# A change to a kernel

A Trainium2 kernel in raw Bass. Each change is traced through the code before it is run; then its result is given, and at the end why.

## The inputs

From the reference program:

~~~python
kernel_name = 'mk_flamingo_gated_d2_seqx_r8_4687a1'
~~~

The reference program's inputs, by name, type and shape:

~~~text
x: float32 [4, 256, 128]
ctx_1024: float32 [4, 512, 128]
g_xattn: float32 [2]
g_ffn: float32 [2]
L0_xattn_Wq: float32 [128, 128]
L0_xattn_bq: float32 [128]
L0_xattn_Wkv: float32 [256, 128]
L0_xattn_bkv: float32 [256]
L0_xattn_q_gamma: float32 [8]
L0_xattn_q_beta: float32 [8]
L0_xattn_k_gamma: float32 [8]
L0_xattn_k_beta: float32 [8]
L0_xattn_Wproj: float32 [128, 128]
L0_xattn_bproj: float32 [128]
L0_ffn_gate_w: float32 [8, 128]
L0_ffn_w_gate: float32 [512, 128]
L0_ffn_w_up: float32 [512, 128]
L0_ffn_w_down: float32 [128, 512]
L0_ffn_A1: float32 [8, 16, 128]
L0_ffn_B1: float32 [8, 512, 16]
L0_ffn_A3: float32 [8, 16, 128]
L0_ffn_B3: float32 [8, 512, 16]
L0_ffn_A2: float32 [8, 16, 512]
L0_ffn_B2: float32 [8, 128, 16]
L1_xattn_ln_m_g: float32 [128]
L1_xattn_ln_m_b: float32 [128]
L1_xattn_ln_l_g: float32 [128]
L1_xattn_ln_l_b: float32 [128]
L1_xattn_Wq: float32 [128, 1024]
L1_xattn_Wkv: float32 [128, 2048]
L1_xattn_Wout: float32 [1024, 128]
L1_ffn_gate_w: float32 [128, 8]
L1_ffn_gate_b: float32 [8]
L1_ffn_W1: float32 [8, 128, 512]
L1_ffn_b1: float32 [8, 512]
L1_ffn_W2: float32 [8, 512, 128]
L1_ffn_b2: float32 [8, 128]
~~~

## The kernel

This version passes the check below. Parts that the changes do not touch are left out, as marked.

~~~python
from contextlib import ExitStack
import concourse.bass as bass
from concourse import mybir
F32 = mybir.dt.float32
F32R = mybir.dt.float32r
BF16 = mybir.dt.bfloat16
I32 = mybir.dt.int32
U32 = mybir.dt.uint32
ALU = mybir.AluOpType
ACT = mybir.ActivationFunctionType
AX = mybir.AxisListType.X
P = 128
BANK = 512
SBUF_END = 229368
EPS = 1e-5
RSQRT_MAGIC = 0x5F3759DF
class Signal:
    def __init__(self, sem, per):
        self.sem, self.per = sem, per
    def after(self, unit, k):
        return unit * self.per + k
class Area:
    def __init__(self, nc, at, end):
        self.nc, self.at, self.end = nc, at, end
    def take(self, name, shape, dtype=F32):
        n = 2 if dtype == BF16 else 4
        for d in shape[1:]:
            n *= d
        at = (self.at + 31) // 32 * 32
        self.at = at + n
        assert self.at <= self.end, (name, self.at, self.end)
        return self.nc.alloc_sbuf_tensor_at(name, shape, dtype, offset=at)
def flamingo(nc, t_in, out):
    x_d, ctx_d = t_in["x"], t_in["ctx_1024"]
    B, NQ, D = x_d.shape
    NC_ = ctx_d.shape[1]
    TQ, TC = NQ // P, NC_ // P
    TK = TC + TQ
    NK = NC_ + NQ
    H = 16
    D0 = D // H
    D1 = t_in["L1_xattn_Wq"].shape[1] // H
    E, R = t_in["L0_ffn_A1"].shape[:2]
    F = t_in["L0_ffn_w_gate"].shape[0]
    FC = F // P
# ... lines 46 to 48 left out
    QUAD = 4
    MAXROW = 3 * D0
    NQUAD = H // QUAD
    NPAIR = H // 2
    V0W = D0 + 1
    V0C = H * V0W + 32 - V0W
    AQ = B * NQUAD
    PR0 = 8
    SLOTS = 4
    G1 = B * NPAIR
# ... lines 59 to 61 left out
    with ExitStack() as ctx:
        def sb(name, shape, dt=F32):
            return ctx.enter_context(nc.sbuf_tensor(name, shape, dt))
        def signal(name, per=1):
            return Signal(ctx.enter_context(nc.semaphore(name)), per)
        ident = sb("ident", [P, P])
        cen = sb("cen", [P, P])
        blk16 = sb("blk16", [P, H])
        rmask = sb("rmask", [P, QUAD])
        identb = sb("identb", [P, P], BF16)
# ... lines 72 to 78 stand in the diff
        gcols = sb("gcols", [P, 6])
        gate0 = sb("gate0", [P, E])
        b1 = sb("b1", [P, F])
        b2 = sb("b2", [P, P])
        gate1 = sb("gate1", [P, E])
        gate1_b = sb("gate1_b", [E, 1])
        lncols = sb("lncols", [P, 4])
        gates_raw = sb("gates_raw", [P, 4])
        gates = sb("gates", [P, 4])
        G_X0, G_X1, G_F0, G_F1 = (gates[:, i:i + 1] for i in range(4))
        xr = sb("xr", [P, B * TQ, P])
        ctx_all = sb("ctx_all", [P, B * TC, P])
# ... lines 91 to 98 stand in the diff
        topf = sb("topf", [P, TQ, 8])
        wsel = sb("wsel", [P, 2, 4, TQ])
        sm = sb("sm", [E, 4])
        scratch = sb("scratch", [P, 2])
        wt = sb("wt", [P, 2 * FC * E * P // (2 * P) , P])
# ... lines 104 to 107 left out
        area = Area(nc, AT, SBUF_END)
# ... lines 109 to 119 left out
        qst = area.take("qst", [P, 2, NQ], F32R)
        q4 = area.take("q4", [P, SLOTS, QUAD, NQ], F32R)
        v0 = area.take("v0", [P, B, TC, V0C])
# ... lines 123 to 133 stand in the diff
        early = Area(nc, area.at - 4 * P * (NT + 5) - 4 * 4 * TC * NQ, area.at - 4 * P * (NT + 5))
        xn0 = early.take("xn0", [P, B, TQ, P])
        sq = early.take("sq", [P, 2, NK])
        kqc = temps.take("kqc", [P, B, NK])
        kf = temps.take("kf", [P, 2, NK])
        rexp = temps.take("rexp", [P, 2, TK, P])
        area = Area(nc, AT, AT + 2 * KQ_BYTES)
# ... lines 141 to 151 left out
        area = Area(nc, AT + 2 * KQ_BYTES, SBUF_END)
# ... lines 153 to 156 left out
        wout = area.take("wout", [P, NPAIR, P])
# ... lines 158 to 160 left out
        at_kqh = area.at
        kqh = area.take("kqh", [P, KS, NK + NQ], F32R)
        kql = area.take("kql", [P, KS, NK + NQ], F32R)
        at_kv = area.at
# ... lines 165 to 167 left out
        cn = area.take("cn", [P, TC, P])
        xnC = area.take("xnC", [P, TQ, P])
# ... lines 170 to 175 left out
        w1 = area.take("w1", [P, E, F])
        xnD = area.take("xnD", [P, 2, TQ, P])
        xTD = area.take("xTD", [P, 2, NQ])
        probT = area.take("probT", [P, NQ])
        maskp = area.take("maskp", [P, 2, TQ, P])
        area = Area(nc, AT, AT + 2 * KQ_BYTES)
        v1 = area.take("v1", [P, TK, H * D1])
        p1 = area.take("p1", [P, 2, 3, 2 * BANK])
        area = Area(nc, AT, AT + 2 * KQ_BYTES)
        hid1 = area.take("hid1", [P, FC, NQ])
        hid1_h = area.take("hid1_h", [P, FC, NQ], F32R)
# ... lines 187 to 197 stand in the diff
            return ps[:, i * BANK:(i + n) * BANK]
        def tok(a, t):
# ... lines 200 to 208 left out
        s_first, s_bias, s_raw, s_small, s_rawkv, s_w1, s_w2 = (
            signal(n) for n in ("s_first", "s_bias", "s_raw", "s_small", "s_rawkv", "s_w1", "s_w2"))
        s_x = [signal(f"s_x{b}") for b in range(B)]
        s_ctx = [signal(f"s_ctx{b}") for b in range(B)]
# ... lines 213 to 234 left out
        d_zm, e_zT, a_zT, e_z, d_xB = (signal(n) for n in ("d_zm", "e_zT", "a_zT", "e_z", "d_xB"))
        a_whigh, g_wlow = signal("a_whigh"), signal("g_wlow")
        d_cn, a_kvc, d_kvc = (signal(n) for n in ("d_cn", "a_kvc", "d_kvc"))
        d_xnC, a_kvl, d_kvl = (signal(n) for n in ("d_xnC", "a_kvl", "d_kvl"))
        e_x, d_xt, a_vX = signal("e_x"), signal("d_xt"), signal("a_vX")
        a_kqH, d_kql = signal("a_kqH", 2), signal("d_kql", 2)
# ... lines 241 to 243 left out
        e_st1, a_exp1 = signal("e_st1", 3), signal("a_exp1", 3)
        g_acc, g_fold = signal("g_acc", 2), signal("g_fold")
        e_pv1, e_den1, d_o1 = signal("e_pv1", 2), signal("e_den1"), signal("d_o1")
        d_xC = signal("d_xC")
        d_xnD, e_xTD, a_xTD, e_lgD, d_smax, a_sm, d_prob, e_pT, d_mask, d_maskb, e_mb, d_xm, e_mT, a_mT, e_b2, a_b2 = (
# ... lines 249 to 255 stand in the diff
        x_v = x_d.rearrange("b (t p) d -> b p t d", p=P)
        ctx_v = ctx_d.rearrange("b (t p) d -> b p t d", p=P)
        out_v = out.rearrange("b (t p) d -> b p t d", p=P)
        def x_of(b):
            return xr[:, TQ * b:TQ * (b + 1), :]
        def ctx_of(b):
            return ctx_all[:, TC * b:TC * (b + 1), :]
# ... lines 263 to 311 left out
        def x_freed(use):
            if use[0] == "proj":
                return d_kql.sem, d_kql.after(use[1], use[2] + 1)
            if use[0] == "v":
                return a_vX.sem, VX_AT[use] + 1
            return d_xt.sem, XT_AT[use] + 1
# ... lines 318 to 400 left out
        def _(pool):
# ... lines 402 to 429 left out
            for kind, slot in ((0, 0), (0, 1), (1, 2), (2, 0), (2, 2), (3, 1)):
                to = emat[:, kind, :, :].rearrange("p v (r s d) -> p v r s d", r=QUAD, s=4)[:, :, :, slot, :]
# ... lines 432 to 442 left out
            def rest(b):
                pool.wait_ge(a_kfh.sem, b + 1)
                pool.tensor_tensor(kfl[:, b, :], kf[:, b % 2, :], kfh[:, b, :], ALU.subtract).then_inc(g_kfl.sem, 1)
# ... lines 446 to 461 left out
            pool.tensor_tensor(wkv_l[:, 0, :, :], raw_kv[:, 0, :, :], wkv_h[:, 0, :, :],
                               ALU.subtract).then_inc(g_wlow.sem, 1)
            pool.wait_ge(a_whigh.sem, 2)
            pool.tensor_tensor(wkv_l[:, 1, :, :], raw_kv[:, 1, :, :], wkv_h[:, 1, :, :],
                               ALU.subtract).then_inc(g_wlow.sem, 1)
            pool.wait_ge(a_whigh.sem, 3)
            pool.tensor_tensor(wq_l[:, :, :], raw_q[:, :, :], wq_h[:, :, :], ALU.subtract).then_inc(g_wlow.sem, 1)
            pool.memset(max_cols[:, :, :, :], 0.0).then_inc(g_cols.sem, 1)
            for g in range(G1):
# ... lines 471 to 474 left out
                pool.tensor_tensor(acc1[:, :], p1[:, s, 0, :], p1[:, s, 1, :], ALU.add).then_inc(g_acc.sem, 1)
                pool.wait_ge(a_exp1.sem, a_exp1.after(g, 3))
                pool.wait_ge(g_acc.sem, g_acc.after(g, 1))
                pool.tensor_tensor(acc1[:, :], acc1[:, :], p1[:, s, 2, :], ALU.add).then_inc(g_acc.sem, 1)
                pool.wait_ge(g_acc.sem, g_acc.after(g, 2))
                if g >= 2:
                    pool.wait_ge(e_den1.sem, g - 1)
# ... lines 482 to 494 stand in the diff
                return act.activation(to, of, ACT.Copy)
            def ident_of(to, of, bias, scale=1.0):
                return act.activation(to, of, ACT.Identity, bias=bias, scale=scale)
# ... lines 498 to 506 left out
            for to, of in bias:
                act.dma_start(to, of).then_inc(s_bias.sem, 16)
            act.wait_ge(e_wT.sem, 1)
            copy(wt0[:, :, :].rearrange("p n d -> p (n d)"), bank(6)).then_inc(a_wT.sem, 1)
            act.wait_ge(e_wT.sem, 2)
            copy(bcols[:, :], bank(7)[:, BANK - 2:BANK]).then_inc(a_wT.sem, 1)
            act.wait_ge(a_wT.sem, 2)
            def prep_context(b):
                act.wait_ge(e_ctxT.sem, b + 1)
                copy(ctxT[:, b, :], bank(2 + b % 2)).then_inc(a_ctxT.sem, 1)
            def prep_tokens(n):
                act.wait_ge(e_xT0.sem, n + 1)
                copy(xT0[:, 2 * n:2 * n + 2, :].rearrange("p b q -> p (b q)"), bank(QUERY_BANK[n])).then_inc(a_xT0.sem, 1)
# ... lines 520 to 614 left out
            for q in range(AQ + 1):
                turning = q >= NQUAD + 1 and q % NQUAD == 1
                ahead = q + SLOTS - 1 < AQ
# ... lines 618 to 686 left out
            def values_out(b, half, t):
                to = v1[:, t, half * BANK:(half + 1) * BANK]
# ... lines 689 to 725 left out
            def routed(i):
                act.wait_ge(e_xTD.sem, i + 1)
                copy(xTD[:, i % 2, :], bank(HEAD_BANK[i])[:, 0:NQ]).then_inc(a_xTD.sem, 1)
            def softmax(i):
                act.wait_ge(d_smax.sem, i + 1)
                act.activation(probT[0:E, :], probT[0:E, :], ACT.Exp, bias=sm[:, 1:2],
                               accum_out=sm[:, 2:3]).then_inc(a_sm.sem, 1)
            def mask_out(i):
                act.wait_ge(e_mT.sem, i + 1)
                copy(maskT[:, i % 2, :], bank(HEAD_BANK[i])[:, 0:NQ]).then_inc(a_mT.sem, 1)
            def bias_out(i):
# ... lines 737 to 739 left out
                copy(sel[:, :, E, :], bank(7)[:, 0:NQ].rearrange("p (t d) -> p t d", t=TQ)).then_inc(a_b2.sem, 1)
            for g in range(G1):
# ... lines 742 to 763 left out
                if g == G1 - 3:
                    softmax(0)
                if g >= G1 - FC:
# ... lines 767 to 789 stand in the diff
        @block.vector
        def _(dve):
            count = [0]
            def step(ins):
                count[0] += 1
                ins.then_inc(d_step.sem, 1)
            def own():
                dve.wait_ge(d_step.sem, count[0])
            def own_first():
                own()
                step(dve.memset(scratch[:, 0:1], 0.0))
            def then(ins):
                step(ins)
                own()
# ... lines 804 to 823 left out
            def moments_of(of, tiles):
                for t in range(tiles):
                    step(dve.bn_stats(stats[:, t, :], of[:, t, :]))
                own_first()
                for t in range(tiles):
                    step(dve.bn_aggr(moments[:, t, :], stats[:, t, :]))
                own()
            def normalise(to, of, tiles, r):
                for t in range(tiles):
                    ins = dve.tensor_scalar(to[:, t, :], of[:, t, :], moments[:, t, 0:1], r[:, t:t + 1],
                                            ALU.subtract, ALU.mult)
                    if t < tiles - 1:
                        step(ins)
                return ins
            def layernorm(to, of, tiles=TQ, twice=False):
                own()
                moments_of(of, tiles)
                vh, y, tmp = (a[:, 0:tiles] for a in rs_small)
                var = moments[:, 0:tiles, 1]
                if twice:
                    then(dve.tensor_scalar(vh, var, -0.5 * (1.0 + EPS), -0.5 * EPS * EPS, ALU.mult, ALU.add))
                else:
                    then(dve.tensor_scalar(vh, var, EPS, -0.5, ALU.add, ALU.mult))
                rsqrt(vh, y, tmp, columns=tiles <= 2)
                return normalise(to, of, tiles, y)
# ... lines 849 to 852 left out
            def norm_x(n):
# ... lines 854 to 856 left out
                tiles = 2 * TQ
                x, to = xr[:, n * tiles:(n + 1) * tiles, :], xn0[:, 2 * n:2 * n + 2, :, :].rearrange("p b t d -> p (b t) d")
                moments_of(x, tiles)
                vh, y, tmp = (a[:, 0:tiles] for a in rs_small)
# ... lines 861 to 870 left out
            def scale0(n):
                dve.wait_ge(e_var.sem, n + 1)
                vh, y, tmp = (a[:, :] for a in rs_wide)
# ... lines 874 to 900 left out
            dve.tensor_reduce(rmask[:, :], ident[:, :].rearrange("p (r c) -> p r c", r=QUAD), AX,
                              ALU.add).then_inc(d_cols.sem, 1)
# ... lines 903 to 919 left out
            def divide0(q):
# ... lines 921 to 926 left out
                to = o0_tok[:, b % 2, :, :].rearrange("p t (r v d) -> p t r v d", r=QUAD, v=NQUAD)[:, :, :, v, :]
                dve.tensor_tensor(to, o[:, :, :, 0:D0],
                                  rden0[:, :, :].rearrange("p t (r o) -> p t r o", o=1)
                                  .to_broadcast([P, TQ, QUAD, D0]), ALU.mult).then_inc(d_out0.sem, 1)
            def residual0(b):
# ... lines 932 to 935 left out
                then(dve.scalar_tensor_tensor(out=x, in0=wide(bproj0[:, :], TQ, P), scalar=G_X0, in1=x,
                                              op0=ALU.mult, op1=ALU.add))
                dve.wait_ge(e_proj.sem, b + 1)
                dve.scalar_tensor_tensor(out=x, in0=halves(bank(7)[:, 0:NQ]), scalar=G_X0, in1=x, op0=ALU.mult,
                                         op1=ALU.add).then_inc(d_xA.sem, 1)
# ... lines 941 to 946 stand in the diff
                if ahead:
                    for n in range(4):
# ... lines 949 to 951 left out
                if ahead:
                    row_max0(q + 2, 4)
                    row_max0(q + 2, 5)
                if ahead:
                    row_max0(q + 2, 6)
# ... lines 957 to 962 stand in the diff
                if i >= 2:
                    dve.wait_ge(e_xTB.sem, i - 1)
                layernorm(xnB[:, i % 2, :, :], x_of(i)).then_inc(d_xnB.sem, 1)
            def top8():
                own_first()
# ... lines 968 to 974 left out
            def route0(i):
# ... lines 976 to 980 left out
                dve.tensor_tensor(wsel[:, k, 0, :], top[:, :, 1], top[:, :, 0], ALU.subtract).then_inc(d_gap.sem, 1)
# ... lines 982 to 1023 left out
            def down0(i):
# ... lines 1025 to 1043 left out
                dve.tensor_tensor(zm[:, 0, :, :], zm[:, 0, :, :], zm[:, 1, :, :], ALU.add).then_inc(d_zm.sem, 1)
                then(dve.scalar_tensor_tensor(out=x_of(i), in0=dsum[:, :, :], scalar=G_F0, in1=x_of(i),
                                              op0=ALU.mult, op1=ALU.add))
            def residual_b(i):
                dve.wait_ge(e_z.sem, i + 1)
                dve.scalar_tensor_tensor(out=x_of(i), in0=halves(bank(5)[:, 0:NQ]), scalar=G_F0, in1=x_of(i),
                                         op0=ALU.mult, op1=ALU.add).then_inc(d_xB.sem, 1)
# ... lines 1051 to 1054 left out
            def half_rsqrt(vh, y, t, half):
                if half == 0:
                    then(dve.tensor_scalar(t.bitcast(I32), vh.bitcast(I32), 1, None, ALU.arith_shift_right))
                    then(dve.tensor_scalar(y.bitcast(I32), t.bitcast(I32), -1.0,
                                           float(RSQRT_MAGIC - (1 << 22) - (1 << 30)), ALU.mult, ALU.add))
                for n in range(1 + half):
# ... lines 1061 to 1101 stand in the diff
                    dve.wait_ge(e_x.sem, X_AT["proj", NPAIR * (n - 1) - 1, 1] + 1)
                dve.tensor_scalar(kv_t[:, 0:NC_], bank(7), lncols[:, 0:1], lncols[:, 1:2],
                                  ALU.mult, ALU.add).then_inc(d_xt.sem, 1)
            def context_low(n):
                dve.wait_ge(*x_freed(("ctx", n)))
                dve.wait_ge(a_kvc.sem, n + 1)
                dve.tensor_tensor(kv_l[:, n % 2, 0:NC_], kv_t[:, 0:NC_], kv_h[:, n % 2, 0:NC_],
                                  ALU.subtract).then_inc(d_kvc.sem, 1)
# ... lines 1110 to 1116 stand in the diff
                                  lncols[:, 3:4], ALU.mult, ALU.add).then_inc(d_xt.sem, 1)
            def latents_low(n):
                dve.wait_ge(*x_freed(("lat", n)))
                dve.wait_ge(a_kvl.sem, n + 1)
                dve.tensor_tensor(kv_l[:, n % 2, NC_:NK], kv_t[:, NC_:NK], kv_h[:, n % 2, NC_:NK],
                                  ALU.subtract).then_inc(d_kvl.sem, 1)
            def proj_low(g, half):
                dve.wait_ge(a_kqH.sem, a_kqH.after(g, half + 1))
                at = slice(half * BANK, (half + 1) * BANK)
                dve.tensor_tensor(kql[:, g % KS, at], bank(X_BANK.get(("proj", g, half), 7)), kqh[:, g % KS, at],
                                  ALU.subtract).then_inc(d_kql.sem, 1)
            def row_max1(g, part):
                dve.wait_ge(e_max1.sem, e_max1.after(g, part + 1))
# ... lines 1130 to 1144 left out
            def divide1(g):
                dve.wait_ge(e_den1.sem, g + 1)
                if g >= OS:
                    dve.wait_ge(e_x.sem, X_AT["wout", (g - OS) // NPAIR] + 1)
# ... lines 1149 to 1151 left out
            def residual_c(b):
                dve.wait_ge(e_x.sem, X_AT["wout", b] + 1)
                dve.scalar_tensor_tensor(out=x_of(b), in0=halves(bank(7)[:, 0:NQ]), scalar=G_X1, in1=x_of(b),
                                         op0=ALU.mult, op1=ALU.add).then_inc(d_xt.sem, 1)
            for i in range(B):
# ... lines 1157 to 1168 left out
                    lora0(i + 1)
                if i == B - 1:
                    proj_low(0, 0)
# ... lines 1172 to 1192 stand in the diff
                then(dve.tensor_scalar(probT[0:E, :], bank(HEAD_BANK[i])[0:E, NQ:2 * NQ], gate1_b[:, :], None, ALU.add))
                then(dve.tensor_reduce(sm[:, 0:1], probT[0:E, :], AX, ALU.max))
                dve.tensor_scalar(sm[:, 1:2], sm[:, 0:1], -1.0, None, ALU.mult).then_inc(d_smax.sem, 1)
            def probs1(i):
                dve.wait_ge(a_sm.sem, i + 1)
                own()
                then(dve.reciprocal(sm[:, 3:4], sm[:, 2:3]))
                dve.tensor_scalar(probT[0:E, :], probT[0:E, :], sm[:, 3:4], None, ALU.mult).then_inc(d_prob.sem, 1)
# ... lines 1201 to 1211 left out
            def wide_masks1(i):
                k = i % 2
                if i >= 2:
                    dve.wait_ge(e_mb.sem, 2 * (i - 1))
                own()
                for t in range(TQ):
                    ins = dve.tensor_scalar(maskb[:, k, t, :, :].rearrange("p e d -> p (e d)"),
                                            iota_ed[:, :, :].rearrange("p e d -> p (e d)"), topf[:, t, 0:1], None,
                                            ALU.is_equal)
                    if t < TQ - 1:
                        step(ins)
                ins.then_inc(d_maskb.sem, 1)
            def masked(i, n):
# ... lines 1225 to 1233 stand in the diff
                dve.wait_ge(e_out1.sem, e_out1.after(i, m + 1))
                if m == 0:
# ... lines 1236 to 1238 left out
                dve.tensor_tensor(sel[:, t, 4 * n:4 * n + 4, :], bank(2 + n).rearrange("p (e d) -> p e d", d=P),
                                  maskp[:, k, t, 4 * n:4 * n + 4].rearrange("p (e o) -> p e o", o=1)
                                  .to_broadcast([P, 4, P]), ALU.mult).then_inc(d_sel.sem, 1)
            def summed1(i, t):
                dve.wait_ge(d_sel.sem, d_sel.after(i, 2 * t + 2))
                dve.wait_ge(a_b2.sem, i + 1)
                dve.tensor_reduce(ysum[:, t, :], sel[:, t, :, :].rearrange("p e d -> p d e"), AX,
                                  ALU.add).then_inc(d_y.sem, 1)
            def residual_d(i):
                dve.wait_ge(d_y.sem, d_y.after(i, 2))
                dve.scalar_tensor_tensor(out=x_of(i), in0=ysum[:, :, :], scalar=G_F1, in1=x_of(i),
# ... lines 1250 to 1292 stand in the diff
            dve.wait_ge(g_cols.sem, 1)
            proj_low(1, 0)
# ... lines 1295 to 1300 left out
            for g in range(G1):
# ... lines 1302 to 1319 left out
                if g + 1 < G1:
                    row_max1(g + 1, 2)
# ... lines 1322 to 1357 stand in the diff
        def _(pe):
            def mm(o, lhsT, rhs, start=True, stop=True):
                return pe.matmul(o, lhsT, rhs, start=start, stop=stop)
# ... lines 1361 to 1369 left out
            def context_turn0(b):
                pe.wait_ge(s_ctx[b].sem, 16)
                if b >= 2:
                    pe.wait_ge(a_ctxT.sem, b - 1)
                transpose_tiles(bank(2 + b % 2), ctx_of(b), TC).then_inc(e_ctxT.sem, 1)
# ... lines 1375 to 1379 left out
            def keys0(b):
                pe.wait_ge(a_ctxT.sem, b + 1)
                mm(bank(KEY_BANK[b]), wt0[:, 1, :], ctxT[:, b, :]).then_inc(e_k0.sem, 1)
# ... lines 1383 to 1393 left out
            def prep_var(n):
# ... lines 1395 to 1398 left out
                for lo, hi in ((0, TC), (TC, TK)):
                    for b in (2 * n, 2 * n + 1):
# ... lines 1401 to 1404 left out
                        for t in range(lo, hi):
                            at = (TK * b + t) * H
# ... lines 1407 to 1566 left out
            for q in range(AQ + 1):
                turning = q >= NQUAD + 1 and q % NQUAD == 1
                ahead = q + 2 < AQ
# ... lines 1570 to 1741 left out
            def scores1(g, u):
# ... lines 1743 to 1751 left out
                for k in (2 * u, 2 * u + 1):
                    o = [bank(2 * (n % 2) + j)[:, (k % 2) * NQ:(k % 2 + 1) * NQ] for j in range(2)]
                    at = slice(k * P, (k + 1) * P)
# ... lines 1755 to 1836 left out
            def turned_in1(i):
                pe.wait_ge(d_xnD.sem, i + 1)
                if i == 0:
                    pe.wait_ge(d_kql.sem, d_kql.after(G1, 0))
                if i == 1:
                    pe.wait_ge(d_o1.sem, G1)
                if i >= 2:
                    pe.wait_ge(a_mT.sem, i)
                transpose_tiles(bank(HEAD_BANK[i]), xnD[:, i % 2, :, :], TQ).then_inc(e_xTD.sem, 1)
            def head1(i):
                pe.wait_ge(a_xTD.sem, i + 1)
                mm(bank(HEAD_BANK[i])[0:E, NQ:2 * NQ], gate1[:, :], xTD[:, i % 2, :]).then_inc(e_lgD.sem, 1)
            def probs1(i):
                pe.wait_ge(d_prob.sem, i + 1)
                if i >= 1:
                    pe.wait_ge(a_b2.sem, i)
                transpose_tiles(bank(7), probT[:, :].rearrange("p (t d) -> p t d", t=TQ), TQ).then_inc(e_pT.sem, 1)
# ... lines 1854 to 1856 left out
            def wide_masks1(i, n):
                pe.wait_ge(d_maskb.sem, i + 1)
                if 2 * i + n >= 1:
                    pe.wait_ge(d_xm.sem, 2 * i + n)
                for e in range(4):
                    for t in range(TQ):
                        ins = mm(bank(4, 2)[:, e * NQ + t * P:e * NQ + (t + 1) * P],
                                 maskb[:, i % 2, t, 4 * n + e, :], identb[:, :])
                ins.then_inc(e_mb.sem, 1)
            def bias1(i):
                pe.wait_ge(a_mT.sem, i + 1)
                if i >= 1:
                    pe.wait_ge(*x_freed(("wout", B - 1)))
                    pe.wait_ge(d_mask.sem, i + 1)
                for t in range(TQ):
                    ins = mm(tok(bank(7), t), maskT[:, i % 2, t * P:(t + 1) * P], b2[:, :])
                ins.then_inc(e_b2.sem, 1)
            def hidden1(i, c):
                if i >= 1 and c == 0:
                    pe.wait_ge(a_gelu.sem, a_gelu.after(i, 0))
                o = bank(c // 2)[:, (c % 2) * NQ:(c % 2 + 1) * NQ]
# ... lines 1878 to 1889 stand in the diff
                    m = 4 * i + 2 * t + n
                    if m >= 2:
                        pe.wait_ge(d_sel.sem, m - 1)
                    cols = slice(n * BANK, (n + 1) * BANK)
                    for c in range(FC):
                        ins = mm_split(bank(2 + n), (tok(hid1_h[:, c, :], t), tok(hid1_l[:, c, :], t)),
                                       (w2_h[:, c, cols], w2_l[:, c, cols]), c == 0, c == FC - 1)
                    ins.then_inc(e_out1.sem, 1)
            for g in range(G1 + 1):
                b, p = divmod(g, NPAIR)
                if g < G1:
# ... lines 1901 to 1912 left out
                    if g == G1 - 3:
                        head1(0)
# ... lines 1915 to 1920 stand in the diff
                    if g + 1 < G1:
                        max1(g + 1, 2)
                    scores1(g, 2)
# ... lines 1924 to 1931 stand in the diff
                    if g + 1 < G1:
                        max_row_in(g + 1)
# ... lines 1934 to 1936 left out
                    if use is not None:
# ... lines 1938 to 1940 left out
                            context_turn(use[1])
                        elif use[0] == "lat":
# ... lines 1943 to 1973 stand in the diff
        'L0_ffn_B1', 'L0_ffn_A3', 'L0_ffn_B3', 'L0_ffn_A2', 'L0_ffn_B2', 'L1_xattn_ln_m_g', 'L1_xattn_ln_m_b',
        'L1_xattn_ln_l_g', 'L1_xattn_ln_l_b', 'L1_xattn_Wq', 'L1_xattn_Wkv', 'L1_xattn_Wout', 'L1_ffn_gate_w',
# ... lines 1976 to 1992 left out
~~~

## The check

Each version is built for the chip and then run in the instruction-level simulator with its race detector on. The run must end, and the outputs must be finite and agree with the reference within bounds. A version can fail by a data race, a semaphore race, a deadlock, NaN or inf, wrong values, a read of memory that it has not written, or a refusal by the build. The simulator fills memory that was never written with NaN and refuses most reads of bytes that still belong to an earlier tile.

## Change 1, to the kernel above

~~~diff
--- before.py
+++ after.py
@@ -72,7 +72,6 @@
         negidentb = sb("negidentb", [P, P], BF16)
         onesb = sb("onesb", [P, P], BF16)
         onesf = sb("onesf", [P, D1])
-        iota_er = sb("iota_er", [P, E, R])
         iota_col = sb("iota_col", [P, P])
         iota_ed = sb("iota_ed", [P, E, P], BF16)
         wt0 = sb("wt0", [P, 4, P])
@@ -91,8 +90,10 @@
         stats = sb("stats", [P, B * TQ, 6])
         moments = sb("moments", [P, B * TQ, 2])
         rs_small = tuple(sb(n, [P, B * TQ]) for n in ("rs_v", "rs_y", "rs_t"))
-        rs_small2 = tuple(sb(n, [P, TQ]) for n in ("rt_v", "rt_y", "rt_t"))
-        moments2 = sb("moments2", [P, TQ, 2])
+        rs_context = tuple(sb(n, [P, B * TC]) for n in ("rc_v", "rc_y", "rc_t"))
+        context_moments = sb("context_moments", [P, B * TC, 2])
+        rs_tokens = tuple(sb(n, [P, (B - 1) * TQ]) for n in ("rt_v", "rt_y", "rt_t"))
+        token_moments = sb("token_moments", [P, (B - 1) * TQ, 2])
         lg = sb("lg", [P, TQ, E])
         top = sb("top", [P, TQ, 8])
         topi = sb("topi", [P, TQ, 8], U32)
@@ -123,11 +124,12 @@
         p0 = area.take("p0", [P, PR0, TC * NQ])
         raw = area.take("raw", [P, NT + 4, P])
         gate0_raw = area.take("gate0_raw", [E, P])
-        temps = Area(nc, area.at, SBUF_END)
+        temps = Area(nc, area.at, SBUF_END - 5 * E * R)
         bcols = temps.take("bcols", [P, 2])
         bcol_raw = temps.take("bcol_raw", [P, 2])
         bv0 = temps.take("bv0", [P, P])
         bproj0 = temps.take("bproj0", [P, P])
+        iota_er = Area(nc, SBUF_END - 5 * E * R, SBUF_END).take("iota_er", [P, E, R])
         rs_wide = tuple(temps.take(n, [P, 2 * TK * H]) for n in ("rw_v", "rw_y", "rw_t"))
         ctxT = temps.take("ctxT", [P, B, NC_])
         xT0 = temps.take("xT0", [P, B, NQ])
@@ -187,11 +189,18 @@
         hid1_l = area.take("hid1_l", [P, FC, NQ], F32R)
         sel = area.take("sel", [P, 2, E + 1, P])
         ysum = area.take("ysum", [P, TQ, P])
+        w1_h = area.take("w1_h", [P, E, F], F32R)
+        xT_h = area.take("xT_h", [P, 2, NQ], F32R)
+        xT_l = area.take("xT_l", [P, 2, NQ], F32R)
         w2_h = Area(nc, at_kv, SBUF_END).take("w2_h", [P, FC, E * P], F32R)
         area = Area(nc, AT + 2 * KQ_BYTES, AT + 2 * KQ_BYTES + 4 * P * 6 * NPAIR)
         w2_l = area.take("w2_l", [P, FC, E * P], F32R)
         maskb = area.take("maskb", [P, 2, TQ, E, P], BF16)
         xm = Area(nc, at_kqh, at_kqh + 4 * E * NQ).take("xm", [P, E, NQ])
+        area = Area(nc, at_kqh, at_kv)
+        xm_h = area.take("xm_h", [P, E, NQ], F32R)
+        xm_l = area.take("xm_l", [P, E, NQ], F32R)
+        w1_l = area.take("w1_l", [P, E, F], F32R)
         maskT = wt0[:, :, :].rearrange("p (k t) d -> p k (t d)", k=2)
         ps = ctx.enter_context(nc.psum_tensor("ps", [P, 8 * BANK], F32))
         def bank(i, n=1):
@@ -249,7 +258,9 @@
             signal(n) for n in ("d_xnD", "e_xTD", "a_xTD", "e_lgD", "d_smax", "a_sm", "d_prob", "e_pT", "d_mask", "d_maskb",
                                 "e_mb", "d_xm", "e_mT", "a_mT", "e_b2", "a_b2"))
         a_w2H, d_w2L = signal("a_w2H"), signal("d_w2L")
-        e_pre1, a_gelu, a_hidH, g_hidL = (signal(n, 2) for n in ("e_pre1", "a_gelu", "a_hidH", "g_hidL"))
+        e_pre1, a_gelu, a_hidH = (signal(n, 2) for n in ("e_pre1", "a_gelu", "a_hidH"))
+        g_hidL, d_hidL = signal("g_hidL"), signal("d_hidL")
+        a_w1H, d_w1L, a_xTh, d_xTl = signal("a_w1H"), signal("d_w1L"), signal("a_xTh"), signal("d_xTl")
         e_out1, d_sel = signal("e_out1", 4), signal("d_sel", 4)
         d_y, d_xD = signal("d_y", 2), signal("d_xD")
         d_step, g_step = signal("d_step"), signal("g_step")
@@ -482,13 +493,12 @@
                 a = acc1[:, :].rearrange("p (j n q) -> p j n q", j=2, n=2)
                 pool.tensor_tensor(fold1[:, s, :, :], a[:, :, 0, :], a[:, :, 1, :], ALU.add).then_inc(g_fold.sem, 1)
             for i in range(B):
-                for n in range(2):
-                    part = slice(2 * n, 2 * n + 2)
-                    pool.wait_ge(a_hidH.sem, a_hidH.after(i, n + 1))
-                    if i >= 1:
-                        pool.wait_ge(e_out1.sem, e_out1.after(i, 0))
-                    pool.tensor_tensor(hid1_l[:, part, :], hid1[:, part, :], hid1_h[:, part, :],
-                                       ALU.subtract).then_inc(g_hidL.sem, 1)
+                part = slice(0, 2)
+                pool.wait_ge(a_hidH.sem, a_hidH.after(i, 1))
+                if i >= 1:
+                    pool.wait_ge(e_out1.sem, e_out1.after(i, 0))
+                pool.tensor_tensor(hid1_l[:, part, :], hid1[:, part, :], hid1_h[:, part, :],
+                                   ALU.subtract).then_inc(g_hidL.sem, 1)
         @block.scalar
         def _(act):
             def copy(to, of):
@@ -767,23 +777,33 @@
                     if g == G1 - FC:
                         act.wait_ge(s_w2.sem, 16 * FC)
                     w2_high(g - (G1 - FC))
-            act.wait_ge(e_pv1.sem, e_pv1.after(G1, 0))
+            def w1_high(c):
+                if c == 0:
+                    act.wait_ge(s_w1.sem, 16)
+                    act.wait_ge(e_pv1.sem, e_pv1.after(G1, 0))
+                copy(w1_h[:, 2 * c:2 * c + 2, :], w1[:, 2 * c:2 * c + 2, :]).then_inc(a_w1H.sem, 1)
             bias_out(0)
+            w1_high(0)
             for i in range(B):
                 if i + 1 < B:
                     routed(i + 1)
+                    act.wait_ge(a_xTD.sem, i + 2)
+                    copy(xT_h[:, (i + 1) % 2, :], xTD[:, (i + 1) % 2, :]).then_inc(a_xTh.sem, 1)
+                    if i == 0:
+                        for c in range(1, E // 2):
+                            w1_high(c)
+                    softmax(i + 1)
                 for n in range(2):
                     act.wait_ge(e_pre1.sem, e_pre1.after(i, n + 1))
-                    if i >= 1:
-                        act.wait_ge(g_hidL.sem, g_hidL.after(i - 1, n + 1))
+                    if i >= 1 and n == 0:
+                        act.wait_ge(g_hidL.sem, i)
+                        act.wait_ge(d_hidL.sem, i)
                     act.activation(hid1[:, 2 * n:2 * n + 2, :].rearrange("p c q -> p (c q)"), bank(n),
                                    ACT.Gelu).then_inc(a_gelu.sem, 1)
                     act.wait_ge(a_gelu.sem, a_gelu.after(i, n + 1))
                     if i >= 1:
                         act.wait_ge(e_out1.sem, e_out1.after(i, 0))
                     copy(hid1_h[:, 2 * n:2 * n + 2, :], hid1[:, 2 * n:2 * n + 2, :]).then_inc(a_hidH.sem, 1)
-                    if n == 0 and i + 1 < B:
-                        softmax(i + 1)
                 if i + 1 < B:
                     mask_out(i + 1)
                     bias_out(i + 1)
@@ -941,6 +961,34 @@
             for q in range(2):
                 for n in range(8):
                     row_max0(q, n)
+            def half_rsqrt(vh, y, t, half):
+                if half == 0:
+                    then(dve.tensor_scalar(t.bitcast(I32), vh.bitcast(I32), 1, None, ALU.arith_shift_right))
+                    then(dve.tensor_scalar(y.bitcast(I32), t.bitcast(I32), -1.0,
+                                           float(RSQRT_MAGIC - (1 << 22) - (1 << 30)), ALU.mult, ALU.add))
+                for n in range(1 + half):
+                    then(dve.tensor_tensor(t, y, y, ALU.mult))
+                    then(dve.tensor_tensor(t, t, vh, ALU.mult))
+                    then(dve.scalar_tensor_tensor(out=y, in0=t, scalar=1.5, in1=y, op0=ALU.add, op1=ALU.mult))
+            def context_stats(b):
+                own()
+                dve.wait_ge(s_ctx[b].sem, 16)
+                for t in range(TC):
+                    step(dve.bn_stats(stats[:, t, :], ctx_of(b)[:, t, :]))
+                own_first()
+                for t in range(TC):
+                    step(dve.bn_aggr(context_moments[:, TC * b + t, :], stats[:, t, :]))
+                own()
+            def context_scale(half):
+                vh, y, tmp = (a[:, :] for a in rs_context)
+                if half == 0:
+                    then(dve.tensor_scalar(vh, context_moments[:, :, 1], EPS, -0.5, ALU.add, ALU.mult))
+                half_rsqrt(vh, y, tmp, half)
+            def spare_slot(q):
+                if 2 <= q < 2 + B:
+                    context_stats(q - 2)
+                if q - 2 - B in (0, 1):
+                    context_scale(q - 2 - B)
             for q in range(AQ + 1):
                 turning = q >= NQUAD + 1 and q % NQUAD == 1
                 ahead = q + 2 < AQ
@@ -957,6 +1005,7 @@
                     row_max0(q + 2, 7)
                 if q >= 1:
                     divide0(q - 1)
+                spare_slot(q)
             residual0(B - 1)
             def norm_b(i):
                 dve.wait_ge(d_xA.sem, i + 1)
@@ -1061,41 +1110,39 @@
                     then(dve.tensor_tensor(t, y, y, ALU.mult))
                     then(dve.tensor_tensor(t, t, vh, ALU.mult))
                     then(dve.scalar_tensor_tensor(out=y, in0=t, scalar=1.5, in1=y, op0=ALU.add, op1=ALU.mult))
-            def context_stats(n):
+            def tokens_stats(tiles, at):
                 own()
-                moments_of(ctx_of(n), TC)
-            def context_scale(n, half):
-                vh, y, tmp = (a[:, 0:TC] for a in rs_small)
-                if half == 0:
-                    then(dve.tensor_scalar(vh, moments[:, 0:TC, 1], EPS, -0.5, ALU.add, ALU.mult))
-                half_rsqrt(vh, y, tmp, half)
-            def tokens_stats(of):
+                for n, t in enumerate(tiles):
+                    step(dve.bn_stats(stats[:, n, :], xr[:, t, :]))
+                own_first()
+                for n in range(len(tiles)):
+                    step(dve.bn_aggr(token_moments[:, at + n, :], stats[:, n, :]))
                 own()
-                for t in range(TQ):
-                    step(dve.bn_stats(stats[:, TC + t, :], of[:, t, :]))
-                own_first()
-                for t in range(TQ):
-                    step(dve.bn_aggr(moments2[:, t, :], stats[:, TC + t, :]))
-                own()
-            def tokens_scale(half, twice):
-                vh, y, tmp = (a[:, :] for a in rs_small2)
-                var = moments2[:, :, 1]
+            def tokens_scale(tiles, half, twice):
+                vh, y, tmp = (a[:, 0:tiles] for a in rs_tokens)
+                var = token_moments[:, 0:tiles, 1]
                 if half == 0 and twice:
                     then(dve.tensor_scalar(vh, var, -0.5 * (1.0 + EPS), -0.5 * EPS * EPS, ALU.mult, ALU.add))
                 elif half == 0:
                     then(dve.tensor_scalar(vh, var, EPS, -0.5, ALU.add, ALU.mult))
                 half_rsqrt(vh, y, tmp, half)
-            def tokens_norm(to, of):
+            def tokens_norm(to, of, at):
                 for t in range(TQ):
-                    ins = dve.tensor_scalar(to[:, t, :], of[:, t, :], moments2[:, t, 0:1], rs_small2[1][:, t:t + 1],
-                                            ALU.subtract, ALU.mult)
+                    ins = dve.tensor_scalar(to[:, t, :], of[:, t, :], token_moments[:, at + t, 0:1],
+                                            rs_tokens[1][:, at + t:at + t + 1], ALU.subtract, ALU.mult)
                     if t < TQ - 1:
                         step(ins)
                 return ins
             def context_norm(n):
                 if n >= 1:
                     dve.wait_ge(e_x.sem, X_AT["ctx", n - 1] + 1)
-                normalise(cn, ctx_of(n), TC, rs_small[1][:, 0:TC]).then_inc(d_cn.sem, 1)
+                for t in range(TC):
+                    at = TC * n + t
+                    ins = dve.tensor_scalar(cn[:, t, :], ctx_of(n)[:, t, :], context_moments[:, at, 0:1],
+                                            rs_context[1][:, at:at + 1], ALU.subtract, ALU.mult)
+                    if t < TC - 1:
+                        step(ins)
+                ins.then_inc(d_cn.sem, 1)
             def context_turned(n):
                 dve.wait_ge(e_x.sem, X_AT["ctx", n] + 1)
                 if n >= 2:
@@ -1110,7 +1157,7 @@
             def latents_norm(n):
                 if n >= 1:
                     dve.wait_ge(e_x.sem, X_AT["lat", n - 1] + 1)
-                tokens_norm(xnC, x_of(n)).then_inc(d_xnC.sem, 1)
+                tokens_norm(xnC, x_of(n), TQ * max(n - 1, 0)).then_inc(d_xnC.sem, 1)
             def latents_turned(n):
                 dve.wait_ge(e_x.sem, X_AT["lat", n] + 1)
                 dve.tensor_scalar(kv_t[:, NC_:NK], bank(X_BANK.get(("lat", n), 7))[:, 0:NQ], lncols[:, 2:3],
@@ -1172,21 +1219,20 @@
                     proj_low(0, 1)
                 residual_b(i)
                 if i == 0:
-                    context_stats(0)
-                    context_scale(0, 0)
-                    context_scale(0, 1)
                     context_norm(0)
                 if i == 1:
                     dve.wait_ge(d_xB.sem, 1)
-                    tokens_stats(x_of(0))
-                    tokens_scale(0, True)
-                    tokens_scale(1, True)
+                    tokens_stats(range(TQ), 0)
+                    tokens_scale(TQ, 0, True)
+                    tokens_scale(TQ, 1, True)
                     latents_norm(0)
             def norm_d(i):
-                dve.wait_ge(*x_freed(("wout", i)))
-                if i >= 2:
-                    dve.wait_ge(e_xTD.sem, i - 1)
-                layernorm(xnD[:, i % 2, :, :], x_of(i)).then_inc(d_xnD.sem, 1)
+                dve.wait_ge(e_xTD.sem, i - 1)
+                if i < B - 1:
+                    tokens_norm(xnD[:, i % 2, :, :], x_of(i), TQ * i).then_inc(d_xnD.sem, 1)
+                else:
+                    dve.wait_ge(*x_freed(("wout", i)))
+                    layernorm(xnD[:, i % 2, :, :], x_of(i)).then_inc(d_xnD.sem, 1)
             def route1(i):
                 dve.wait_ge(e_lgD.sem, i + 1)
                 own()
@@ -1225,9 +1271,34 @@
                 dve.wait_ge(e_mb.sem, 2 * i + n + 1)
                 if i >= 1:
                     dve.wait_ge(e_pre1.sem, e_pre1.after(i - 1, 2))
-                dve.tensor_tensor(xm[:, 4 * n:4 * n + 4, :], bank(4, 2).rearrange("p (e q) -> p e q", e=4),
-                                  xTD[:, i % 2, :].rearrange("p (o q) -> p o q", o=1).to_broadcast([P, 4, NQ]),
-                                  ALU.mult).then_inc(d_xm.sem, 1)
+                at = slice(4 * n, 4 * n + 4)
+                mask = bank(4, 2).rearrange("p (e q) -> p e q", e=4)
+                def spread(x):
+                    return x[:, i % 2, :].rearrange("p (o q) -> p o q", o=1).to_broadcast([P, 4, NQ])
+                if i == 0:
+                    dve.tensor_tensor(xm[:, at, :], mask, spread(xTD), ALU.mult).then_inc(d_xm.sem, 1)
+                else:
+                    dve.wait_ge(d_xTl.sem, i)
+                    step(dve.tensor_tensor(xm_h[:, at, :], mask, spread(xT_h), ALU.mult))
+                    dve.tensor_tensor(xm_l[:, at, :], mask, spread(xT_l), ALU.mult).then_inc(d_xm.sem, 1)
+            def tokens_low(i):
+                dve.wait_ge(a_xTh.sem, i)
+                dve.tensor_tensor(xT_l[:, i % 2, :], xTD[:, i % 2, :], xT_h[:, i % 2, :],
+                                  ALU.subtract).then_inc(d_xTl.sem, 1)
+            def w1_low(c):
+                dve.wait_ge(a_w1H.sem, c + 1)
+                if c == 0:
+                    dve.wait_ge(d_kql.sem, d_kql.after(G1, 0))
+                    dve.wait_ge(e_st1.sem, e_st1.after(G1, 0))
+                dve.tensor_tensor(w1_l[:, 2 * c:2 * c + 2, :], w1[:, 2 * c:2 * c + 2, :], w1_h[:, 2 * c:2 * c + 2, :],
+                                  ALU.subtract).then_inc(d_w1L.sem, 1)
+            def hidden_low(i):
+                part = slice(2, 4)
+                dve.wait_ge(a_hidH.sem, a_hidH.after(i, 2))
+                if i >= 1:
+                    dve.wait_ge(e_out1.sem, e_out1.after(i, 0))
+                dve.tensor_tensor(hid1_l[:, part, :], hid1[:, part, :], hid1_h[:, part, :],
+                                  ALU.subtract).then_inc(d_hidL.sem, 1)
             def select1(i, t, n):
                 k = i % 2
                 m = 2 * t + n
@@ -1250,43 +1321,43 @@
                                          op0=ALU.mult, op1=ALU.add).then_inc(d_xD.sem, 1)
             def first_slot(g):
                 b, p = divmod(g, NPAIR)
-                if b + 1 < B:
-                    if p == 0:
-                        context_stats(b + 1)
-                    if p in (1, 2):
-                        context_scale(b + 1, p - 1)
+                rest = (B - 1) * TQ
+                if b + 1 < B and p == 3:
+                    context_norm(b + 1)
+                if g == 0:
+                    dve.wait_ge(d_xB.sem, B)
+                    dve.wait_ge(d_xnC.sem, 1)
+                    tokens_stats(range(TQ, 2 * TQ), 0)
+                if g == 1:
+                    tokens_scale(rest, 0, True)
+                if b == B - 1:
+                    if p == 2:
+                        tokens_stats(range(0, 2 * TQ), 0)
                     if p == 3:
-                        context_norm(b + 1)
-                else:
-                    if p in (0, 2):
-                        tokens_stats(x_of(p // 2))
-                    if p in (1, 3):
-                        tokens_scale(1, False)
+                        tokens_scale(rest, 0, False)
                     if p == 4:
-                        step(dve.memset(probT[:, :], 0.0))
-                    if p == 5:
-                        route1(0)
+                        tokens_norm(xnD[:, 0, :, :], x_of(0), 0).then_inc(d_xnD.sem, 1)
                     if p == 6:
                         masks1(0)
             def second_slot(g):
                 b, p = divmod(g, NPAIR)
-                if b + 1 < B:
-                    if p == 0:
-                        if b == 0:
-                            dve.wait_ge(d_xB.sem, B)
-                        tokens_stats(x_of(b + 1))
-                    if p in (1, 2):
-                        tokens_scale(p - 1, True)
+                rest = (B - 1) * TQ
+                if b + 1 < B and p == 3:
+                    latents_norm(b + 1)
+                if g == 0:
+                    tokens_stats(range(2 * TQ, B * TQ), TQ)
+                if g == 1:
+                    tokens_scale(rest, 1, True)
+                if b == B - 1:
+                    if p == 2:
+                        tokens_stats(range(2 * TQ, 3 * TQ), 2 * TQ)
                     if p == 3:
-                        latents_norm(b + 1)
-                else:
-                    if p in (0, 2):
-                        tokens_scale(0, False)
-                    if p in (1, 3):
-                        dve.wait_ge(*x_freed(("wout", p // 2)))
-                        tokens_norm(xnD[:, p // 2, :, :], x_of(p // 2)).then_inc(d_xnD.sem, 1)
-                if g >= G1 - FC + 1:
-                    w2_low(g - (G1 - FC + 1))
+                        tokens_scale(rest, 1, False)
+                    if p == 4:
+                        tokens_norm(xnD[:, 1, :, :], x_of(1), TQ).then_inc(d_xnD.sem, 1)
+                        step(dve.memset(probT[:, :], 0.0))
+                    if p == 5:
+                        route1(0)
             def w2_low(c):
                 dve.wait_ge(a_w2H.sem, c + 1)
                 dve.tensor_tensor(w2_l[:, c, :], w2[:, c, :], w2_h[:, c, :], ALU.subtract).then_inc(d_w2L.sem, 1)
@@ -1322,36 +1393,46 @@
                 second_slot(g)
                 if g + 3 < G1:
                     proj_low(g + 3, 1)
+                if g == G1 - 1:
+                    masked(0, 0)
                 if g >= 1:
                     divide1(g - 1)
                 if g == G1 - 3:
                     probs1(0)
+                    w2_low(0)
                 if g == G1 - 2:
+                    w2_low(1)
                     wide_masks1(0)
                 if g == G1 - 1:
-                    masked(0, 0)
-                    w2_low(FC - 1)
                     masked(0, 1)
+                    w2_low(2)
+                    w2_low(3)
             divide1(G1 - 1)
             for i in range(B):
                 if i + 1 < B:
                     route1(i + 1)
+                    tokens_low(i + 1)
                     probs1(i + 1)
+                if i == 0:
+                    for c in range(E // 2):
+                        w1_low(c)
+                if i + 1 < B:
                     masks1(i + 1)
                     wide_masks1(i + 1)
+                hidden_low(i)
                 if i == 0:
                     residual_c(B - 1)
+                if i + 2 < B:
+                    norm_d(i + 2)
+                if i + 1 < B:
+                    masked(i + 1, 0)
                 select1(i, 0, 0)
                 select1(i, 0, 1)
                 if i + 1 < B:
-                    masked(i + 1, 0)
+                    masked(i + 1, 1)
                 summed1(i, 0)
-                if i + 2 < B:
-                    norm_d(i + 2)
                 select1(i, 1, 0)
                 select1(i, 1, 1)
-                if i + 1 < B:
-                    masked(i + 1, 1)
                 summed1(i, 1)
                 residual_d(i)
         @block.tensor
@@ -1878,12 +1959,21 @@
                 for e in range(E):
                     if c == 0 and e % 4 == 0:
                         pe.wait_ge(d_xm.sem, 2 * i + e // 4 + 1)
-                    mm(o, w1[:, e, c * P:(c + 1) * P], xm[:, e, :], e == 0, False)
+                    if i == 0:
+                        mm(o, w1[:, e, c * P:(c + 1) * P], xm[:, e, :], e == 0, False)
+                        continue
+                    if i == 1 and c == 0 and e % 2 == 0:
+                        pe.wait_ge(d_w1L.sem, e // 2 + 1)
+                    at = slice(c * P, (c + 1) * P)
+                    mm(o, w1_h[:, e, at], xm_h[:, e, :], e == 0, False)
+                    mm(o, w1_h[:, e, at], xm_l[:, e, :], False, False)
+                    mm(o, w1_l[:, e, at], xm_h[:, e, :], False, False)
                 ins = mm(o, b1[:, c * P:(c + 1) * P], maskT[:, i % 2, :], False, True)
                 if c % 2 == 1:
                     ins.then_inc(e_pre1.sem, 1)
             def down1(i, t):
-                pe.wait_ge(g_hidL.sem, g_hidL.after(i, 2))
+                pe.wait_ge(g_hidL.sem, i + 1)
+                pe.wait_ge(d_hidL.sem, i + 1)
                 if i == 0:
                     pe.wait_ge(d_w2L.sem, FC)
                 for n in range(2):
@@ -1915,6 +2005,9 @@
                     if g == G1 - 1:
                         masks1(0)
                         wide_masks1(0, 0)
+                if g == G1:
+                    wide_masks1(0, 1)
+                    bias1(0)
                 if g >= 1:
                     values1(g - 1, (0, 1, 2, 3))
                 if g < G1:
@@ -1924,8 +2017,6 @@
                     if g + 3 < G1:
                         project(g + 3, 1)
                 if g >= 1:
-                    if g == G1:
-                        wide_masks1(0, 1)
                     values1(g - 1, (4, 5))
                     sums1(g - 1)
                 if g < G1:
@@ -1943,31 +2034,30 @@
                             latents_turn(use[1])
                         else:
                             outputs1(use[1])
-            bias1(0)
             pe.wait_ge(s_w1.sem, 16)
             for i in range(B):
                 ahead = i + 1 < B
+                if ahead:
+                    turned_in1(i + 1)
                 hidden1(i, 0)
                 if ahead:
-                    turned_in1(i + 1)
+                    head1(i + 1)
                 hidden1(i, 1)
                 if ahead:
-                    head1(i + 1)
+                    probs1(i + 1)
                 hidden1(i, 2)
-                if ahead:
-                    probs1(i + 1)
                 hidden1(i, 3)
                 if ahead:
                     masks1(i + 1)
                 if i == 0:
                     outputs1(B - 1)
-                down1(i, 0)
                 if ahead:
                     wide_masks1(i + 1, 0)
-                down1(i, 1)
+                down1(i, 0)
                 if ahead:
                     wide_masks1(i + 1, 1)
                     bias1(i + 1)
+                down1(i, 1)
 _INS = ['x', 'ctx_1024', 'g_xattn', 'g_ffn', 'L0_xattn_Wq', 'L0_xattn_bq', 'L0_xattn_Wkv', 'L0_xattn_bkv',
         'L0_xattn_q_gamma', 'L0_xattn_q_beta', 'L0_xattn_k_gamma', 'L0_xattn_k_beta', 'L0_xattn_Wproj',
         'L0_xattn_bproj', 'L0_ffn_gate_w', 'L0_ffn_w_gate', 'L0_ffn_w_up', 'L0_ffn_w_down', 'L0_ffn_A1',
~~~

### Trace

**Step 1, the hunks.**
- `iota_er` moves from `sb` to an `Area` at `SBUF_END - 5*E*R`; `temps` ends there.
- `rs_small2`/`moments2` become `rs_context`, `context_moments`, `rs_tokens`, `token_moments`.
- New overlays: `w1_h`, `xT_h`, `xT_l` after `ysum`; `xm_h`, `xm_l`, `w1_l` over `kqh`/`kql`.
- Semaphores: `g_hidL` per 1, `d_hidL`, `a_w1H`, `d_w1L`, `a_xTh`, `d_xTl`.
- Pool: only half 0 of `hid1_l`. ACT: `w1_high`, the `xT_h` copy, earlier `softmax`; the `e_pv1` wait moves behind `bias_out(0)`.
- DVE: context statistics in the layer-0 loop, batched token statistics, split `masked`, `tokens_low`, `w1_low`, `hidden_low`, new tail order.
- PE: `hidden1` with three F32R products for i>=1; `wide_masks1(0,1)` and `bias1(0)` before `values1(31)`; new tail order.

**Step 2, space.** The indices give TQ=2, TC=4, NQ=256, B=4, E=8, FC=4, P=128, H*D1=1024. The area at AT takes 4096·3 + 9216 + 1024 + 16384 + 2048·2 = 43008 bytes. `v1` + `p1` = 24576 + 24576 = 49152 already fit there. `xm_h`+`xm_l`+`w1_l` = 8192+8192+16384 = 32768. `kqh`+`kql` = 8192·KS, and projecting three ahead suggests KS=4, so this is an exact fit from the same aligned start. KS stands in an omitted line. The `sb` tensors shrink slightly. For `iota_er`, 5*E*R leaves room for 4*E*R and alignment if E*R is 32 or more. The extents of the middle areas and the total of `temps` are not printed.

**Step 3, do the new overlays hit live `v1`/`p1`?** Offsets: `w1_h` 22528–38912, `xT_h` 38912–40960, `xT_l` 40960–43008. `p1` slot 0 is 24576–36864, slot 1 is 36864–49152. `w1_high(0)` writes 22528–26624, touching `v1` and slot 0 (g=30). It waits `e_pv1` = 64; PE reaches `values1(31)` only after `sums1(30)`, which consumes the Pool fold of 30. Slot 1 (g=31) is touched by `xT_h[:,1]` and by `w1_high(3)`, and Pool may still be adding it when `e_pv1` reaches 64. But both come after `routed(1)`, which waits `e_xTD` 2, and `turned_in1(1)` has `pe.wait_ge(d_o1.sem, G1)`. That comes from `divide1(31)`, behind `e_den1` 32 and therefore behind the Pool fold.

**Step 4, `bias_out(0)` before the `e_pv1` wait.** It writes `sel[:, :, E, :]`: `sel` starts at 12288, so the bytes are 16384–16896 and 20992–21504. In `v1` these are tile 4 columns 0–127 and tile 5 columns 128–255, head pairs 0 and 1. `values1(31)` reads pair 7, columns 896–1023. Pairs 0 and 1 of the last batch were read at g=24 and 25, before `bias1(0)` in PE order. The Trainium skill's TensorE page states that matmuls complete in program order, so `e_b2` covers those reads. The bytes are disjoint from the pending ones.

**Step 5, bank 7 and banks 4/5 in PE slot g=32.** `bias1(0)` waits `a_mT` 1, which follows `e_mT`, then `d_mask`, hence DVE's read of the probabilities in bank 7. The later user, `probs1(1)`, waits `a_b2` 1. `wide_masks1(0,1)` waits `d_xm` 1. DVE issues `masked(0,0)` at g=31 before `divide1(30)`, needing only `e_mb` 1, which PE gives before `values1(30)`. `masked(0,1)` follows `divide1(30)`, so no cycle forms with `sums1(30)`.

**Step 6, layer-1 statistics.** `latents_norm(n)` reads `TQ*max(n-1,0)`: n=1→0, 2→2, 3→4. At g=0 tiles 2,3 go to entries 0,1 and tiles 4–7 to 2–5. The overwrite of batch 0's entries waits `d_xnC` 1. At batch 3, p=2, tiles 0–3 go to 0–3 and tiles 4,5 to 4,5; `norm_d(2)` reads entries 4,5. Does x_of(2) already hold `residual_c(2)` at g=26? `divide1(23)` is at g=24, so it is possible by then, but the issuing place lies in omitted lines 1302 to 1319. The printed lines do not decide it. `xnD` for 0 and 1 is written at g=28; `head1(0)` is at g=29 and `turned_in1(0)` already waits for all projections, so the supply is in time.

**Step 7, context statistics.** q=2..5 compute batches 0–3 after `s_ctx[b]`; q=6,7 scale. `own()` precedes reuse of `stats`, and `half_rsqrt` is defined before the loop. `context_norm(n)` indexes TC*n+t, at most 15 of 16.

**Step 8, tail, i=0.** PE `turned_in1(1)` waits `d_xnD` 2 and `d_o1` 32, both issued before DVE's tail. `hidden1(0,0)` needs `d_xm` 1 and 2. ACT `routed(1)`, `xT_h`, `w1_high(1..3)`, then `softmax(1)` waits `d_smax` 2 from `route1(1)`, which needs `head1(1)`, placed after `hidden1(0,0)` with no gelu needed. PE `probs1(1)` gets `d_prob` 2. DVE `w1_low` waits `d_kql` and `e_st1` = 96 before writing over `kql`. `hidden_low(0)` waits `a_hidH` 2, fed by `hidden1(0,3)`, which does not depend on it. `residual_c(3)` waits `outputs1(3)`, before `down1(0,0)`. `masked(1,0)` waits `e_mb` 3, now also before `down1(0,0)`, and gives `d_xm` 3 before `wide_masks1(1,1)` asks. `bias1(1)` waits `a_mT` 2, given before `bias_out(1)`. `down1(0,1)` follows and feeds the selects. No cycle.

**Step 9, tail, i=1 and i=3.** `hidden1(1,0)` waits `d_xm` 3, 4 and `d_w1L` 1..4; `w1_h` is covered through `w1_low`. `xm_h` aliases `xm`: `masked(1,·)` waits `e_pre1` 2, so batch 0's reads are over. Only the second product increments `d_xm`; the skill's VectorE queue is strict FIFO, and `normalise` signals the same way. Rewriting `xT_h[:,1]` for i=3 waits `e_xTD` 4; PE had already passed `d_xm` 4. ACT's gelu at i=1, n=0 waits both low halves, and `down1(i)` waits `i + 1` of each. At i=3 no ahead call runs and the counts end at 4.

**Step 10, numbers and operands.** `mask` is 0 or 1, so `xm_h` is an exact choice from `xT_h`; high·high + high·low + low·high drops only low·low. A single fp32 bias product closes each group with `start=False`. DVE reads one PSUM operand and writes SBUF, which is legal.

**Step 11, `iota_er` late use.** Layer 0's FFN probably reads it while layer-1 areas reach toward SBUF_END. The omitted allocation lines hide whether anything covers it.

**Step 12, weighing.** No printed line yields a fault. The riskiest new access is `xT_h`/`w1_h` over `p1` slot 1, closed by `pe.wait_ge(d_o1.sem, G1)`. The residual risks are `residual_c(2)` against g=26, and the last bytes of SBUF. The forecast is a pass.

Verdict before the run: it passes the check (chance of passing: 73 in 100).

### Result

The version passed the check. It also gave the right result on a Trainium2 chip.

## Why change 1 passed

A near version deadlocked:

~~~text
DeadlockException: Deadlock detected!
simulate(): machine quiescent with 53 timeline(s) still parked — deadlock:
  core 0 I-2034: parked on SemWait { wait: SyncWait { sync_type: semaphore, id: 213, ant_name: Some("e_pv1"), wait_mode: sem_ge_imm, wait_value: Some(66), wait_reg: None }, receive_overhead_ns: 8 }
  core 0 I-219: parked on SemWait { wait: SyncWait { sync_type: semaphore, id: 247, ant_name: Some("d_xD"), wait_mode: sem_ge_imm, wait_value: Some(1), wait_reg: None }, receive_overhead_ns: 0 }
[cut]
~~~

From that version to this one:

~~~diff
--- before.py
+++ after.py
@@ -781,5 +781,5 @@
                 if c == 0:
                     act.wait_ge(s_w1.sem, 16)
-                    act.wait_ge(e_pv1.sem, e_pv1.after(G1, 2))
+                    act.wait_ge(e_pv1.sem, e_pv1.after(G1, 0))
                 copy(w1_h[:, 2 * c:2 * c + 2, :], w1[:, 2 * c:2 * c + 2, :]).then_inc(a_w1H.sem, 1)
             bias_out(0)
~~~

`w1_high(0)` is the easiest place to break. `w1_h` starts at byte 22528 of an area that `v1` (0 to 24576) and `p1` still use, so its first copy, 22528 to 26624, covers columns 512 to 1023 of `v1` tile 5. `values1(31)` reads pair 7 there, columns 896 to 1023. `act.wait_ge(e_pv1.sem, e_pv1.after(G1, 0))` orders the copy behind that read.

The number must also be reachable. By the code, `e_pv1` has `per` 2, `after` is `unit * self.per + k`, and G1 is 32. Units 0 to 31 end at 64, so `after(G1, 0)` is 64, the complete count. The near version's `after(G1, 2)` is 66, which would need a unit 32. Its message shows a wait on `e_pv1` for 66 still parked.

The Scalar queue (likely I-2034) then never reaches `routed(1)` or the first Gelu. `a_hidH` stays at 0, so `g_hidL` and `d_hidL` stay at 0, and `down1(0, 0)`, the selections and `residual_d(0)` do not follow. This matches I-219, parked on `d_xD` for 1.

`w1_high(1)` to `w1_high(3)` and the `xT_h` copy come after `routed(1)`. That needs `turned_in1(1)`, which has `pe.wait_ge(d_o1.sem, G1)`, so they start after the last softmax fold of `p1`.

The trace in hindsight. The forecast was right. Step 3 decided it: it evaluated the `e_pv1` wait as 64 and tied it to the overlay. It did not say that 64 is also the total, so a higher target could never be met, and step 12 named the `d_o1` wait as the main one.

Step 2's "shrink slightly" holds: the new statistics tensors add 440 bytes and the removed ones free 40, while `iota_er` frees 4*E*R, 512 bytes with E=8 and R=16.

Steps 2, 6 and 11 rested on left-out lines: KS, the place of `residual_c(2)` and the late life of `iota_er`. The result shows that the build accepts the space and that none of the three gives a fault in the check; the omitted lines stay unseen.

To carry over. When a wait is added so that a buffer can be written over another's bytes, check both that its count covers the last reader and that it does not exceed the total the producer ever posts: with `per` 2 and 32 units, `after(G1, 0)` is the end and `after(G1, 2)` hangs.
